# Layer-normalised, adjacency-masked multi-head self-attention with output projection and residual add

A Trainium2 kernel in raw Bass, and a series of changes to it. Each change is traced through the code, then its result is given.

`program` calls only `fast_attention`, which walks eight batches, each as four units of four heads; a unit has 32 score tiles (eight key tiles by four heads). For each tile the PE writes scores to PSUM, the Vector engine adds the mask, the Scalar engine takes `Exp` in place in `ring`, the PE multiplies by `v_sb`, and for key tiles 0 to 5 the Pool engine forms partial row sums. Between the tiles lie chunks, placed by `chunk_slots`, which prepare the next unit's q, k and v, the next batch's normalised input and the previous batch's output. The sync engine issues all DMAs, among them `load_x`, `load_edges` and `restack`. Order between engines comes only from semaphores that hold running totals, with thresholds computed from the batch, unit, tile and chunk numbers; the first and last batches are traced separately and the middle ones run in a `Fori` loop.

## The inputs

The reference program's inputs, by name, type and shape:

~~~text
x: float32 [8, 1024, 512]
adj: int32 [8, 1024, 1024]
L0_gnn_Wq: float32 [512, 512]
L0_gnn_bq: float32 [512]
L0_gnn_Wk: float32 [512, 512]
L0_gnn_bk: float32 [512]
L0_gnn_Wv: float32 [512, 512]
L0_gnn_bv: float32 [512]
L0_gnn_Wo: float32 [512, 512]
L0_gnn_bo: float32 [512]
~~~

## The kernel

This version passes the check below. Parts that the changes do not touch are left out, as marked.

~~~python
import concourse.bass as bass
from concourse import mybir
from contextlib import ExitStack
B, S, D, H, P = 8, 1024, 512, 16, 128
DH = D // H
DC = D // P
QT = S // P
HG = P // DH
SCALE = float(DH) ** -0.5
EPS = 1e-5
MASKED = -1e30
F32 = mybir.dt.float32
I32 = mybir.dt.int32
ALU = mybir.AluOpType
ACT = mybir.ActivationFunctionType
AX = mybir.AxisListType
def general_attention(nc, always, flag, x, adj, Wq, bq, Wk, bk, Wv, bv, Wo, bo, ident, out, scratch):
    qT_s, kT_s, v_s, o_s = scratch
    ctx = ExitStack()
    with ctx:
        def sb(name, shape, dt=F32):
            return ctx.enter_context(nc.sbuf_tensor("g_" + name, shape, dt))
        def sem(name):
            return ctx.enter_context(nc.semaphore("g_" + name))
# ... lines 25 to 48 left out
        ps = ctx.enter_context(nc.psum_tensor("g_ps", [P, 8, 512], F32))
# ... lines 50 to 68 left out
        WEIGHTS = 16 * 9
        TOKT = B * QT
        x_t = x.rearrange("b (t p) d -> (b t) p d", p=P)
        out_t = out.rearrange("b (t p) d -> (b t) p d", p=P)
        v_t = v_s.rearrange("b (t p) d -> (b t) p d", p=P)
        o_t = o_s.rearrange("b (t p) d -> (b t) p d", p=P)
        qk_t = [s.rearrange("b (c p) (t n) -> b t p c n", p=P, n=P) for s in (qT_s, kT_s)]
        block = ctx.enter_context(nc.Block())
        def gated(eng, program):
            if always:
                program()
                return
            wanted = eng.value_load(flag, min_val=0, max_val=1)
            with eng.If(wanted > 0):
                program()
        @block.sync
        def _(sp):
            def program():
                for n, wt in enumerate((Wq, Wk, Wv, Wo)):
                    sp.dma_start(w[n][:], wt.rearrange("(c p) n -> p c n", p=P)).then_inc(loaded, 16)
                for n, bias_ in enumerate((bq, bk)):
                    sp.dma_start(bqk[n][:], bias_).then_inc(loaded, 16)
                sp.dma_start(bv_row[:], bv.partition_broadcast(P)).then_inc(loaded, 16)
                sp.dma_start(bo_row[:], bo.partition_broadcast(P)).then_inc(loaded, 16)
                sp.dma_start(idt[:], ident).then_inc(loaded, 16)
                with sp.Fori(0, B) as b:
                    for t in range(QT):
                        i = b * QT + t
                        sp.dma_start(x_in[:], x_t[bass.ds(i, 1)].rearrange("a p d -> p (a d)")).then_inc(x_loaded, 16)
                        sp.wait_ge(proj_copied, 3 * i + 3)
                        for n in range(2):
                            sp.dma_start(qk_t[n][bass.ds(b, 1), t].rearrange("a p c n -> p (a c) n"), qkT[n][:]).then_inc(qkv_stored, 16)
                        sp.dma_start(v_t[bass.ds(i, 1)].rearrange("a p d -> p (a d)"), v_out[:]).then_inc(qkv_stored, 16)
                sp.wait_ge(qkv_stored, 48 * TOKT)
                with sp.Fori(0, B) as b:
                    sp.dma_start(edges[:], adj[bass.ds(b, 1)].rearrange("a (t p) k -> p (a t) k", p=P)).then_inc(edges_loaded, 16)
                    with sp.Fori(0, H) as h:
                        u = b * H + h
                        sp.dma_start(qT[:], qT_s[bass.ds(b, 1), bass.ds(h * DH, DH)].rearrange("a p n -> p (a n)")).then_inc(head_loaded, 16)
                        sp.dma_start(kT[:], kT_s[bass.ds(b, 1), bass.ds(h * DH, DH)].rearrange("a p n -> p (a n)")).then_inc(head_loaded, 16)
                        sp.dma_start(v[:], v_s[bass.ds(b, 1), :, bass.ds(h * DH, DH)].rearrange("a (t p) n -> p (a t) n", p=P)).then_inc(head_loaded, 16)
                        sp.wait_ge(o_copied, QT * u + QT)
                        sp.dma_start(o_s[bass.ds(b, 1), :, bass.ds(h * DH, DH)].rearrange("a (t p) n -> p (a t) n", p=P), o_h[:]).then_inc(o_stored, 16)
                sp.wait_ge(o_stored, 16 * B * H)
                with sp.Fori(0, TOKT) as i:
                    sp.dma_start(o_in[:], o_t[bass.ds(i, 1)].rearrange("a p d -> p (a d)")).then_inc(o_loaded, 16)
                    sp.dma_start(x_in[:], x_t[bass.ds(i, 1)].rearrange("a p d -> p (a d)")).then_inc(o_loaded, 16)
                    sp.wait_ge(y_done, i + 1)
                    sp.dma_start(out_t[bass.ds(i, 1)].rearrange("a p d -> p (a d)"), y_out[:]).then_inc(y_stored, 16)
                sp.wait_ge(y_stored, 16 * TOKT)
            gated(sp, program)
        @block.vector
        def _(dve):
            def program():
                nc.vector.memset(eps[:], EPS).then_inc(eps_set, 1)
                dve.wait_ge(loaded, WEIGHTS)
                with dve.Fori(0, TOKT) as i:
                    dve.wait_ge(x_loaded, 16 * i + 16)
                    nc.vector.bn_stats(stats[:], x_in[:]).then_inc(stats_ready, 1)
                    dve.wait_ge(stats_ready, i + 1)
                    nc.vector.memset(gap[:], 0.0)
                    nc.vector.bn_aggr(mv[:], stats[:]).then_inc(mv_ready, 1)
                    dve.wait_ge(rstd_ready, i + 1)
                    nc.vector.tensor_scalar(xn[:], x_in[:], mv[:, 0:1], rstd[:], ALU.subtract, ALU.mult).then_inc(xn_ready, 1)
                    dve.wait_ge(proj_ready, i + 1)
                    for n in range(2):
                        for m in range(DC):
                            last = nc.vector.tensor_scalar(qkT[n][:, m, :], ps_q[n][:, m, :], bqk[n][:, m:m + 1], None, ALU.add)
                        last.then_inc(proj_copied, 1)
                    nc.vector.tensor_tensor(v_out[:], ps_v, bv_row[:], ALU.add).then_inc(proj_copied, 1)
                    dve.wait_ge(qkv_stored, 48 * i + 48)
                with dve.Fori(0, B) as b:
                    dve.wait_ge(edges_loaded, 16 * b + 16)
                    nc.vector.tensor_scalar(bias[:], edges[:], 0.0, MASKED, ALU.is_equal, ALU.mult).then_inc(bias_ready, 1)
                    dve.wait_ge(bias_ready, b + 1)
                    nc.vector.memset(gap[:], 0.0)
                    with dve.Fori(0, H) as h:
                        for t in range(QT):
                            n = (b * H + h) * QT + t
                            dve.wait_ge(score_ready, n + 1)
                            nc.vector.tensor_tensor(masked[:], ps_s, bias[:, t, :], ALU.add).then_inc(masked_ready, 1)
                            dve.wait_ge(masked_ready, n + 1)
                            nc.vector.reduce_max(rowmax[:], masked[:], AX.X).then_inc(max_ready, 1)
                            dve.wait_ge(max_ready, n + 1)
                            nc.vector.tensor_scalar(shift[:], rowmax[:], -SCALE, None, ALU.mult).then_inc(shift_ready, 1)
                            dve.wait_ge(probT_ready, n + 1)
                            nc.vector.tensor_copy(probT[:], ps_pt).then_inc(probT_copied, 1)
                            nc.vector.reciprocal(rinv[:], rowsum[:]).then_inc(rinv_ready, 1)
                            dve.wait_ge(rinv_ready, n + 1)
                            dve.wait_ge(o_ready, n + 1)
                            nc.vector.tensor_scalar(o_h[:, t, :], ps_o, rinv[:], None, ALU.mult).then_inc(o_copied, 1)
                        dve.wait_ge(o_stored, 16 * (b * H + h) + 16)
                with dve.Fori(0, TOKT) as i:
                    dve.wait_ge(o_loaded, 32 * i + 32)
                    dve.wait_ge(oT_ready, i + 1)
                    nc.vector.tensor_copy(oT[:], ps_t).then_inc(oT_copied, 1)
                    dve.wait_ge(y_ready, i + 1)
                    nc.vector.tensor_tensor(y[:], ps_y, bo_row[:], ALU.add).then_inc(y_biased, 1)
                    dve.wait_ge(y_biased, i + 1)
                    nc.vector.tensor_tensor(y_out[:], y[:], x_in[:], ALU.add).then_inc(y_done, 1)
                    dve.wait_ge(y_stored, 16 * i + 16)
            gated(dve, program)
        @block.scalar
        def _(act):
            def program():
                act.wait_ge(eps_set, 1)
                with act.Fori(0, TOKT) as i:
                    act.wait_ge(mv_ready, i + 1)
                    nc.scalar.activation(lnv[:], mv[:, 1:2], ACT.Ln, bias=eps[:]).then_inc(ln_ready, 1)
                    act.wait_ge(ln_ready, i + 1)
                    nc.scalar.activation(rstd[:], lnv[:], ACT.Exp, scale=-0.5).then_inc(rstd_ready, 1)
                    act.wait_ge(xT_ready, i + 1)
                    nc.scalar.activation(hT[:], ps_t, ACT.Relu).then_inc(hT_ready, 1)
                with act.Fori(0, B * H) as u:
                    for t in range(QT):
                        n = u * QT + t
                        act.wait_ge(shift_ready, n + 1)
                        nc.scalar.activation(prob[:], masked[:], ACT.Exp, bias=shift[:], scale=SCALE, accum_out=rowsum[:]).then_inc(prob_ready, 1)
            gated(act, program)
        @block.tensor
        def _(pe):
            def program():
                pe.wait_ge(loaded, WEIGHTS)
                with pe.Fori(0, TOKT) as i:
                    pe.wait_ge(xn_ready, i + 1)
                    for c in range(DC):
                        last = nc.tensor.transpose(ps_t[:, c, :], xn[:, c * P:(c + 1) * P], idt[:])
                    last.then_inc(xT_ready, 1)
                    pe.wait_ge(hT_ready, i + 1)
                    for n in range(2):
                        for m in range(DC):
                            for c in range(DC):
                                nc.tensor.matmul(ps_q[n][:, m, :], w[n][:, c, m * P:(m + 1) * P], hT[:, c, :], start=c == 0, stop=c == DC - 1)
                    for c in range(DC):
                        last = nc.tensor.matmul(ps_v, hT[:, c, :], w[2][:, c, :], start=c == 0, stop=c == DC - 1)
                    last.then_inc(proj_ready, 1)
                with pe.Fori(0, B * H) as u:
                    pe.wait_ge(head_loaded, 48 * u + 48)
                    for t in range(QT):
                        n = u * QT + t
                        for half in range(2):
                            last = nc.tensor.matmul(ps[:, 4 + half, :], qT[:, t * P:(t + 1) * P], kT[:, half * 512:(half + 1) * 512], start=True, stop=True)
                        last.then_inc(score_ready, 1)
                        pe.wait_ge(prob_ready, n + 1)
                        for k in range(QT):
                            last = nc.tensor.transpose(ps_pt[:, k, :], prob[:, k * P:(k + 1) * P], idt[:])
                        last.then_inc(probT_ready, 1)
                        pe.wait_ge(probT_copied, n + 1)
                        for k in range(QT):
                            last = nc.tensor.matmul(ps_o, probT[:, k, :], v[:, k, :], start=k == 0, stop=k == QT - 1)
                        last.then_inc(o_ready, 1)
                with pe.Fori(0, TOKT) as i:
                    pe.wait_ge(o_loaded, 32 * i + 32)
                    for c in range(DC):
                        last = nc.tensor.transpose(ps_t[:, c, :], o_in[:, c * P:(c + 1) * P], idt[:])
                    last.then_inc(oT_ready, 1)
                    pe.wait_ge(oT_copied, i + 1)
                    for c in range(DC):
                        last = nc.tensor.matmul(ps_y, oT[:, c, :], w[3][:, c, :], start=c == 0, stop=c == DC - 1)
                    last.then_inc(y_ready, 1)
            gated(pe, program)
F16 = mybir.dt.float16
BF16 = mybir.dt.bfloat16
HALF = 512
UNITS = D // P
STEPS = QT
TILES = STEPS * HG
UP = 64.0
RING = 2 * HG
BOUND_SQ = 36.0 ** 2 * 0.96
PROJ = [("q", 0), ("q", 1), ("k", 0), ("k", 1)]
def chunk_slots(up, first, last):
    if up == 0:
        ys = [] if first else [("y", t) for t in range(QT)]
        at = list(enumerate(PROJ + [("v", 0)])) + [(5 + n, y) for n, y in enumerate(ys)] + [(13, ("v", 1)), (14, ("n", 0))]
    elif up < UNITS - 1:
# ... lines 245 to 250 left out
def chunk_list(up, first, last):
    return [c for _, c in sorted(chunk_slots(up, first, last).items())]
PRO_CHUNKS = [("t", n) for n in range(QT)] + PROJ + [("v", 0), ("v", 1), ("n", 0)]
ALL = "qkvtyn"
SPLIT = "qkt"
def count(kinds, chunks):
    return sum(c[0] in kinds for c in chunks)
def chunks_before(kinds, b, up, first):
    n = count(kinds, PRO_CHUNKS)
    here = sum(count(kinds, chunk_list(k, first, False)) for k in range(up))
    if first:
        return n + here
    zero = sum(count(kinds, chunk_list(k, True, False)) for k in range(UNITS))
    each = sum(count(kinds, chunk_list(k, False, False)) for k in range(UNITS))
    return (b * each + (n + zero - each)) + here
def fast_attention(nc, x, adjT, Wq, bq, Wk, bk, Wv, bv, Wo, bo, ident, headones, rowones, out, flag_out):
    ctx = ExitStack()
    with ctx:
        def sb(name, shape, dt=F32):
            return ctx.enter_context(nc.sbuf_tensor(name, shape, dt))
        def sem(name):
            return ctx.enter_context(nc.semaphore(name))
        w_hi = [sb(f"w{n}_hi", [P, DC, D], F16) for n in "qkvo"]
        w_lo = [sb(f"w{n}_lo", [P, DC, D], F16) for n in "qkvo"]
        WQ, WK, WV, WO = range(4)
        b_in = sb("b_in", [P, 3, DC])
        b_up = sb("b_up", [P, 3, DC])
        bo_row = sb("bo_row", [P, D])
        idt = sb("idt", [P, P])
        head1 = sb("head1", [P, HG], BF16)
        ones = sb("ones", [P, 2, DH])
        eps = sb("eps", [P, 1])
        gap = sb("gap", [P, 1])
        mask = sb("mask", [P, QT, S], BF16)
        edges = sb("edges", [P, S], I32)
        hT_hi, hT_lo = sb("hT_hi", [P, DC, S], F16), sb("hT_lo", [P, DC, S], F16)
        oT_hi, oT_lo = sb("oT_hi", [P, DC, S], F16), sb("oT_lo", [P, DC, S], F16)
        x_in = sb("x_in", [P, 2, D])
        stats, mv = sb("stats", [P, QT, 6]), sb("mv", [P, QT, 2])
        rstd = sb("rstd", [P, QT])
# ... lines 291 to 301 left out
        ps = ctx.enter_context(nc.psum_tensor("ps", [P, 8, HALF], F32))
        BANK_O, BANK_D, BANK_M = 4, 6, 7
        ps_o = ps[:, BANK_O:BANK_O + 2, :].rearrange("p a n -> p (a n)")
        misc = ps[:, BANK_M, :]
        def ps_s(j):
            return ps[:, 2 * (j % 2):2 * (j % 2) + 2, :].rearrange("p a n -> p (a n)")
        names = ("w_loaded_0 w_loaded_1 w_hi_ready w_lo_ready const_ready const_loaded x_loaded_0 x_loaded_1 edges_loaded stack_loaded stored_0 stored_1 "
                 "chunk_ready chunk_act chunk_free score_ready score_masked prob_ready pv_done sum_done den_done "
                 "o_copied ln_done rden_ready o_scaled o_hi_ready o_ready shuffled mask_ready x_stats x_stat_each x_mean ln_var rstd_ready "
                 "x_normed x_biased y_ready norms_ready")
        s = {n: sem(n) for n in names.split()}
        x_loaded = [s["x_loaded_0"], s["x_loaded_1"]]
        w_loaded = [s["w_loaded_0"], s["w_loaded_1"]]
        stored = [s["stored_0"], s["stored_1"]]
        x_t = x.rearrange("b (t p) d -> b t p d", p=P)
        out_t = out.rearrange("b (t p) d -> b t p d", p=P)
        adj_t = adjT.rearrange("b (t p) q -> b t p q", p=P)
        def at(b):
            return bass.ds(b, 1)
        def slot_of(kt, h):
            return kt % 2 * HG + h
        def staging(n):
            return ring[:, 4 * (n % 2):4 * (n % 2) + 2, :].rearrange("p a (c n) -> p (a c) n", n=D)
        def last_base():
            return chunks_before(ALL, B - 1, UNITS - 1, False) + 0
        def unit_no(b, up):
            return b * UNITS + up
        def x_landed(eng, b, first, use, t):
            before = QT if first else b * (3 * QT // 2) + QT // 2
            within = {"y": 0, "s": 0 if first else QT // 2, "n": QT // 2 if first else QT}[use]
            eng.wait_ge(x_loaded[t % 2], 16 * (before + within + t // 2 + 1))
        def chunk_no(b, up, first, last, kind, t):
            return chunks_before(ALL, b, up, first) + chunk_list(up, first, last).index((kind, t))
        def split_no(b, up, first, last, kind, t):
            here = chunk_list(up, first, last)
            return chunks_before(SPLIT, b, up, first) + count(SPLIT, here[:here.index((kind, t))])
        block = ctx.enter_context(nc.Block())
        @block.sync
        def _(sp):
            def load_x(b, t):
                sp.dma_start(x_in[:, t % 2, :], x_t[at(b), t].rearrange("a p d -> p (a d)")).then_inc(x_loaded[t % 2], 16)
            def restack(parity, kind):
                for h in range(HG):
                    for quarter, hl in enumerate({"q": (0, 1, 0, 1), "k": (0, 0, 1, 1)}[kind]):
                        sp.dma_start(stack[kind][quarter * DH:(quarter + 1) * DH, parity, h, :],
                                     part[kind][h * DH:(h + 1) * DH, hl, :]).then_inc(s["stack_loaded"], 16)
            def load_edges(b, t):
                sp.dma_start(edges[:], adj_t[at(b), t].rearrange("a p q -> p (a q)")).then_inc(s["edges_loaded"], 16)
            for n, wt in enumerate((Wq, Wk, Wv, Wo)):
                if n >= 2:
                    sp.wait_ge(s["w_lo_ready"], n - 1)
                sp.dma_start(staging(n), wt.rearrange("(c p) n -> p c n", p=P)).then_inc(w_loaded[n % 2], 16)
                if n == 1:
                    for m, bias in enumerate((bq, bk, bv)):
                        sp.dma_start(b_in[:, m, :], bias).then_inc(s["const_loaded"], 16)
                    sp.dma_start(bo_row[:], bo.partition_broadcast(P)).then_inc(s["const_loaded"], 16)
                    sp.dma_start(idt[:], ident).then_inc(s["const_loaded"], 16)
                    sp.dma_start(head1[:], headones).then_inc(s["const_loaded"], 16)
                    sp.dma_start(ones[:], rowones).then_inc(s["const_loaded"], 16)
            for t in range(QT):
                if t >= 2:
                    sp.wait_ge(s["x_stats"], t - 1)
                load_x(0, t)
            for t in range(QT):
# ... lines 366 to 369 left out
                load_x(0, t)
                if t:
                    sp.wait_ge(s["mask_ready"], t)
                load_edges(0, t)
            for n, kind in enumerate("qk"):
                sp.wait_ge(s["chunk_free"], QT + 2 * n + 2)
                restack(0, kind)
            def graph(b, first, last):
                for up in range(UNITS):
                    U = unit_no(b, up)
                    slots = chunk_slots(up, first, last)
                    for m in range(2 * STEPS):
                        kind, t = slots.get(m, (" ", 0))
                        if up == 0 and not first:
                            if m < 2:
                                sp.wait_ge(s["chunk_ready"], chunks_before(ALL, b, 0, first) - len(PROJ) - 3 - 1 + m)
                                load_x(b - 1, m)
                            if kind == "y":
                                sp.wait_ge(s["y_ready"], (b - 1) * QT + t + 1)
                                sp.dma_start(out_t[at(b - 1), t].rearrange("a p d -> p (a d)"), y_out[:, t % 2, :]).then_inc(stored[t % 2], 16)
                                if t < QT - 2:
                                    load_x(b - 1, t + 2)
                        if kind in "qk" and t == 1:
                            sp.wait_ge(s["chunk_free"], chunk_no(b, up, first, last, kind, t) + 1)
                            restack((up + 1) % 2, kind)
                        if last:
                            continue
                        if up == 1 and m < 2:
                            if not first:
                                sp.wait_ge(s["y_ready"], b * QT - 1 + m)
                            else:
                                sp.wait_ge(s["chunk_ready"], QT - 1 + m)
                            load_x(b + 1, m)
                        if up == 2 and m < QT - 2:
                            sp.wait_ge(s["x_stats"], (b + 1) * QT + m + 1)
                            load_x(b + 1, m + 2)
                        if up == 2 and QT <= m < QT + 2:
                            sp.wait_ge(s["x_stats"], (b + 1) * QT + m - 1)
                            load_x(b + 1, m - QT)
                        if up == 2 and m == 2 * STEPS - 1:
                            sp.wait_ge(s["mask_ready"], (b + 1) * QT)
                            load_edges(b + 1, 0)
                        if up == UNITS - 1 and m % 2 == 0 and m:
                            sp.wait_ge(s["mask_ready"], (b + 1) * QT + m // 2)
                            load_edges(b + 1, m // 2)
                        if kind == "t" and t < QT - 2:
                            sp.wait_ge(s["chunk_ready"], chunk_no(b, up, first, last, "t", t) + 1)
                            load_x(b + 1, t + 2)
            graph(0, True, False)
            with sp.Fori(1, B - 1) as b:
                graph(b, False, False)
            graph(B - 1, False, True)
            for t in range(QT):
                if t < 2:
                    sp.wait_ge(s["y_ready"], (B - 1) * QT - 1 + t)
                    load_x(B - 1, t)
            for t in range(QT):
                sp.wait_ge(s["y_ready"], (B - 1) * QT + t + 1)
                sp.dma_start(out_t[B - 1, t], y_out[:, t % 2, :]).then_inc(stored[t % 2], 16)
                if t < QT - 2:
# ... lines 430 to 433 left out
        def _(pe):
            def chunk(b, up, first, last, kind, t, hg):
                n = chunk_no(b, up, first, last, kind, t)
                emit_chunk(n, split_no(b, up, first, last, "k", 1) if kind == "n" else None, kind, t, hg, b, up)
            def emit_chunk(n, splits, kind, t, hg, b, up):
                if kind == "t":
                    pe.wait_ge(s["x_normed"], (b + 1) * QT + t + 1)
                if kind == "y":
                    pe.wait_ge(s["o_ready"], UNITS * b)
                if kind == "n":
                    pe.wait_ge(s["chunk_act"], splits + 1)
                if not (isinstance(n, int) and n == 0):
                    pe.wait_ge(s["chunk_free"], n)
                cols = slice(hg * P, (hg + 1) * P)
                if kind == "t":
# ... lines 449 to 473 left out
                                                 start=k + c == 0, stop=k == 2 and c == DC - 1)
                i.then_inc(s["chunk_ready"], 1)
            def scores(U, up, j):
                kt, h = divmod(j, HG)
                T = U * TILES + j
                if j == 0:
                    pe.wait_ge(s["stack_loaded"], 16 * 2 * HG * 4 * (U + 1))
                if not (isinstance(T, int) and T < 2):
                    pe.wait_ge(s["score_masked"], T - 1)
                for half in range(2):
                    i = nc.tensor.matmul(ps[:, 2 * (j % 2) + half, :], stack["k"][:, up % 2, h, kt * P:(kt + 1) * P],
                                         stack["q"][:, up % 2, h, half * HALF:(half + 1) * HALF], start=True, stop=True)
                i.then_inc(s["score_ready"], 1)
            def pv(U, up, kt, half, very_first):
                if half == 0:
                    pe.wait_ge(s["prob_ready"], U * TILES + HG * (kt + 1))
                if kt == 0 and half == 0 and not very_first:
                    pe.wait_ge(s["o_copied"], 2 * U)
                for h in range(HG):
                    i = nc.tensor.matmul(ps[h * DH:(h + 1) * DH, BANK_O + half, :], v_sb[:, up % 2, kt, h * DH:(h + 1) * DH],
# ... lines 494 to 506 left out
            def tail(U, up, m):
                if m in (0, 2):
                    pv(U, up, STEPS - 1, m // 2, False)
                if m == 1:
                    pe.wait_ge(s["sum_done"], 16 * U + 16)
                    den(in_acc, False, False)
                if m == 3:
                    den(in_ring(STEPS - 1), False, True)
            def graph(b, first, last):
                for up in range(UNITS):
                    U = unit_no(b, up)
                    slots = chunk_slots(up, first, last)
                    for j in range(TILES):
                        kt, h = divmod(j, HG)
                        if j + 1 < TILES:
                            scores(U, up, j + 1)
                        elif not (last and up == UNITS - 1):
                            scores(U + 1, up + 1, 0)
                        if kt == 0 and not (first and up == 0):
                            tail(U - 1, (up + 1) % 2, j)
                        if kt and h % 2 == 0:
                            pv(U, up, kt - 1, h // 2, first and up == 0)
                        if kt == 4 and h == 3:
                            if not (first and up == 0):
                                pe.wait_ge(s["ln_done"], U)
                            pe.wait_ge(s["sum_done"], 16 * U + 8)
                            den(in_acc, True, False)
                        if kt == 7 and h == 3:
                            den(in_ring(STEPS - 2), False, False)
                        if j % 2 == 1 and j // 2 in slots:
                            kind, t = slots[j // 2]
                            chunk(b, up, first, last, kind, t, (up + 1) % UNITS)
            pe.wait_ge(s["const_loaded"], 16 * 7)
            for n, (kind, t) in enumerate(PRO_CHUNKS):
                if n == 0:
                    pe.wait_ge(s["w_lo_ready"], 4)
                emit_chunk(n, count(SPLIT, PRO_CHUNKS) - 1, kind, t, 0, -1, 0)
            scores(0, 0, 0)
            graph(0, True, False)
            with pe.Fori(1, B - 1) as b:
                graph(b, False, False)
            graph(B - 1, False, True)
            U = B * UNITS - 1
# ... lines 550 to 555 left out
        def _(act):
            def exp(U, j):
                act.wait_ge(s["score_masked"], U * TILES + j + 1)
                r = ring[:, slot_of(*divmod(j, HG)), :]
                nc.scalar.activation(r, r, ACT.Exp, scale=SCALE / UP / UP).then_inc(s["prob_ready"], 1)
            def chunk(n, kind, t, up, hg, restacked, normed, spare):
                act.wait_ge(s["chunk_ready"], n + 1)
                half = slice(t * HALF, (t + 1) * HALF)
                if kind == "t":
                    nc.scalar.activation(hT_hi[:, :, t * P:(t + 1) * P], misc.rearrange("p (c n) -> p c n", n=P), ACT.Relu).then_inc(s["chunk_act"], 1)
                elif kind in "qk":
                    j = "qk".index(kind)
                    if normed is not None:
                        act.wait_ge(s["chunk_ready"], normed)
                    nc.scalar.activation(squares[:, j, half], misc, ACT.Square, bias=b_in[:, j, hg:hg + 1], scale=1 / UP)
                    if restacked is not None:
                        act.wait_ge(s["stack_loaded"], restacked)
                    nc.scalar.activation(part[kind][:, 0, half], misc, ACT.Identity, bias=b_up[:, j, hg:hg + 1]).then_inc(s["chunk_act"], 1)
                elif kind == "v":
                    if spare is not None:
                        act.wait_ge(s["pv_done"], spare)
                    nc.scalar.activation(v_sb[:, (up + 1) % 2, t * QT // 2:(t + 1) * QT // 2, :],
                                         misc.rearrange("p (c n) -> p c n", n=P), ACT.Copy).then_inc(s["chunk_free"], 1)
            def copy_o(U, half):
                if half == 0 and not (isinstance(U, int) and U == 0):
                    act.wait_ge(s["o_ready"], U)
                act.wait_ge(s["pv_done"], 16 * U + 15 + half)
                nc.scalar.activation(o_raw[:, half * HALF:(half + 1) * HALF], ps[:, BANK_O + half, :], ACT.Copy).then_inc(s["o_copied"], 1)
            def reciprocal(U):
                act.wait_ge(s["den_done"], 4 * U + 4)
                nc.scalar.activation(rden[:], ps[:, BANK_D, :], ACT.Ln).then_inc(s["ln_done"], 1)
                act.wait_ge(s["ln_done"], U + 1)
                nc.scalar.activation(rden[:], rden[:], ACT.Exp, scale=-1.0).then_inc(s["rden_ready"], 1)
            def o_high(U, c, y_read):
                act.wait_ge(s["o_scaled"], U + 1)
                if y_read is not None:
                    act.wait_ge(s["chunk_ready"], y_read)
                nc.scalar.activation(oT_hi[:, c, :], o_raw[:], ACT.Identity, bias=b_up[:, 2, c:c + 1]).then_inc(s["o_hi_ready"], 1)
            def rstds(g):
                act.wait_ge(s["x_mean"], g + 1)
                nc.scalar.activation(rstd[:], mv[:, :, 1], ACT.Ln, bias=eps[:]).then_inc(s["ln_var"], 1)
                act.wait_ge(s["ln_var"], g + 1)
                nc.scalar.activation(rstd[:], rstd[:], ACT.Exp, scale=-0.5).then_inc(s["rstd_ready"], 1)
            def graph(b, first, last):
                for up in range(UNITS):
                    U = unit_no(b, up)
                    slots = chunk_slots(up, first, last)
                    for j in range(TILES):
                        exp(U, j)
                        if not (first and up == 0):
                            if j in (1, 3):
                                copy_o(U - 1, j // 2)
                            if j == 4:
                                reciprocal(U - 1)
                            if j == 8:
                                y_read = None
                                if up == 1 and not first:
                                    y_read = chunk_no(b, 0, first, last, "y", QT - 1) + 1
                                o_high(U - 1, (up - 1) % UNITS, y_read)
                        if up == 2 and j == 24 and not last:
                            rstds(b + 1)
                        if j % 2 == 0 and j // 2 - 1 in slots:
                            kind, t = slots[j // 2 - 1]
                            if kind in "qkvt":
                                normed = restacked = spare = None
                                if kind in "qk":
                                    normed = chunk_no(b, up, first, last, "q", 0)
                                    restacked = 16 * 2 * HG * 4 * (U + 1)
                                if kind == "v" and not (first and up == 0):
                                    spare = 16 * U
                                chunk(chunk_no(b, up, first, last, kind, t), kind, t, up, (up + 1) % UNITS, restacked, normed, spare)
            nc.scalar.preload_act_table_set("natural_log_exp_and_others")
            for n in range(4):
                act.wait_ge(w_loaded[n % 2], 16 * (n // 2 + 1))
                nc.scalar.activation(w_hi[n][:], staging(n), ACT.Copy, scale=UP).then_inc(s["w_hi_ready"], 1)
            act.wait_ge(s["const_ready"], 4)
            rstds(0)
            for n, (kind, t) in enumerate(PRO_CHUNKS):
# ... lines 634 to 639 left out
            U = B * UNITS - 1
# ... lines 641 to 645 left out
        def _(dve):
# ... lines 647 to 700 left out
            def to_mask(g, kt):
                dve.wait_ge(s["edges_loaded"], 16 * (g * QT + kt + 1))
                nc.vector.tensor_scalar(mask[:, kt, :], edges[:], 0.0, MASKED, ALU.is_equal, ALU.mult).then_inc(s["mask_ready"], 1)
            def spread(U):
                dve.wait_ge(s["rden_ready"], U + 1)
# ... lines 706 to 708 left out
            def scale_o(U):
                dve.wait_ge(s["shuffled"], 2 * U + 2)
                dve.wait_ge(s["o_copied"], 2 * U + 2)
                nc.vector.tensor_tensor(o_raw[:], o_raw[:], rden_all[:], ALU.mult).then_inc(s["o_scaled"], 1)
            def o_low(U, c):
                dve.wait_ge(s["o_hi_ready"], U + 1)
                nc.vector.scalar_tensor_tensor(out=oT_lo[:, c, :], in0=o_raw[:], scalar=b_up[:, 2, c:c + 1], in1=oT_hi[:, c, :],
                                               op0=ALU.add, op1=ALU.subtract).then_inc(s["o_ready"], 1)
            def graph(b, first, last):
                for up in range(UNITS):
                    U = unit_no(b, up)
                    slots = chunk_slots(up, first, last)
                    for j in range(TILES):
                        kt, h = divmod(j, HG)
                        if up == 0 and j == 0:
                            dve.wait_ge(s["mask_ready"], (b + 1) * QT)
                        masked(U, j, first and up == 0)
                        if not (first and up == 0):
                            if j == 6:
                                spread(U - 1)
                            if j == 7:
                                scale_o(U - 1)
                            if j == 9:
                                o_low(U - 1, (up - 1) % UNITS)
                        if up == 2 and not last:
                            if j % 2 == 1 and j < 2 * QT:
                                statistic(b, first, b + 1, j // 2)
                            if j == 21:
                                means(b + 1)
                        if up == UNITS - 1 and not last:
                            if j % 2 == 0 and j < 2 * QT:
                                normalise(b, first, b + 1, j // 2)
                            if h == HG - 1:
                                dve.wait_ge(s["score_masked"], U * TILES + j + 1)
                                to_mask(b + 1, kt)
                        if j % 2 == 1 and (j - 3) // 2 in slots and j >= 3:
                            kind, t = slots[(j - 3) // 2]
                            if kind != "v":
                                n = chunk_no(b, up, first, last, kind, t)
                                ns = split_no(b, up, first, last, kind, t)
                                chunk(n, ns, kind, t, (up + 1) % UNITS, b - 1 if kind == "y" else None, None)
            nc.vector.memset(eps[:], EPS).then_inc(s["const_ready"], 1)
            nc.vector.memset(norms[:], 0.0).then_inc(s["const_ready"], 1)
            for n in range(4):
                dve.wait_ge(s["w_hi_ready"], n + 1)
                nc.vector.scalar_tensor_tensor(out=w_lo[n][:], in0=staging(n), scalar=UP, in1=w_hi[n][:], op0=ALU.mult, op1=ALU.subtract)\
                    .then_inc(s["w_lo_ready"], 1)
            dve.wait_ge(s["const_loaded"], 16 * 7)
            nc.vector.tensor_scalar(b_up[:], b_in[:], UP, None, ALU.mult).then_inc(s["const_ready"], 1)
            nc.vector.memset(gap[:], 0.0).then_inc(s["const_ready"], 1)
            dve.wait_ge(s["const_ready"], 4)
            for t in range(QT):
                statistic(None, True, 0, t)
# ... lines 762 to 772 left out
            U = B * UNITS - 1
            spread(U)
            scale_o(U)
            o_low(U, UNITS - 1)
            base = last_base()
            for t in range(QT):
                chunk(base + t, None, "y", t, 0, B - 1, None)
        @block.gpsimd
        def _(pool):
            def sums(U, kt, h, very_first):
                group, k = divmod(kt, 3)
                pool.wait_ge(s["prob_ready"], U * TILES + HG * kt + h + 1)
                if k == 1 and h == 0:
                    if group == 1:
                        pool.wait_ge(s["den_done"], 4 * U + 1)
                    elif not very_first:
                        pool.wait_ge(s["den_done"], 4 * U - 1)
                first = ring[:, slot_of(kt - 1, h), :] if k == 1 else acc[:, h, :]
                nc.gpsimd.tensor_tensor(acc[:, h, :], first, ring[:, slot_of(kt, h), :], ALU.add).then_inc(s["sum_done"], 1)
            def bias_x(b, first, g, t):
                if b is None:
                    pool.wait_ge(x_loaded[t % 2], 16 * (B * (3 * QT // 2) - QT // 2 + t // 2 + 1))
                else:
                    x_landed(pool, b, first, "y", t)
                nc.gpsimd.tensor_tensor(x_in[:, t % 2, :], x_in[:, t % 2, :], bo_row[:], ALU.add).then_inc(s["x_biased"], 1)
            def graph(b, first, last):
                for up in range(UNITS):
                    U = unit_no(b, up)
                    for kt in range(STEPS):
                        if up == 0 and not first:
                            for t in {1: (0, 1), 2: (), 3: (2,), 4: (3, 4), 5: (5, 6), 6: (7,)}.get(kt, ()):
                                bias_x(b, first, b - 1, t)
                        if kt in (1, 2, 4, 5):
                            for h in range(HG):
                                sums(U, kt, h, first and up == 0)
            pool.wait_ge(s["const_loaded"], 16 * 7)
            graph(0, True, False)
            with pool.Fori(1, B - 1) as b:
                graph(b, False, False)
            graph(B - 1, False, True)
            for t in range(QT):
                bias_x(None, False, B - 1, t)
def program(nc, x, adjT, Wq, bq, Wk, bk, Wv, bv, Wo, bo, ident, headones, rowones, out):
    fast_attention(nc, x, adjT, Wq, bq, Wk, bk, Wv, bv, Wo, bo, ident, headones, rowones, out, None)
def kernel(x, adj, L0_gnn_Wq, L0_gnn_bq, L0_gnn_Wk, L0_gnn_bk, L0_gnn_Wv, L0_gnn_bv, L0_gnn_Wo, L0_gnn_bo):
    import numpy as np
    import concourse.bacc as bacc
    from concourse.bass_utils import run_bass_kernel_spmd
    nc = bacc.Bacc("TRN2", target_bir_lowering=False, num_devices=1)
    heads = np.arange(P)[:, None] // DH == np.arange(HG)
    rows = np.broadcast_to(np.arange(DH) % 2 == np.arange(2)[:, None], (P, 2, DH))
    arrays = {
        "x": x, "adjT": np.swapaxes(np.asarray(adj), 1, 2),
        "Wq": L0_gnn_Wq, "bq": np.asarray(L0_gnn_bq).reshape(DC, P).T, "Wk": L0_gnn_Wk, "bk": np.asarray(L0_gnn_bk).reshape(DC, P).T,
        "Wv": L0_gnn_Wv, "bv": np.asarray(L0_gnn_bv).reshape(DC, P).T, "Wo": L0_gnn_Wo, "bo": L0_gnn_bo,
        "ident": np.eye(P, dtype=np.float32), "headones": heads.astype(mybir.dt.np(BF16)), "rowones": rows.astype(np.float32),
    }
    arrays = {n: np.ascontiguousarray(a) for n, a in arrays.items()}
    args = [nc.dram_tensor(n, a.shape, mybir.dt.from_np(a.dtype), kind="ExternalInput").ap() for n, a in arrays.items()]
    out = nc.dram_tensor("out", (B, S, D), F32, kind="ExternalOutput").ap()
    program(nc, *args, out)
    r = run_bass_kernel_spmd(nc, [arrays], core_ids=[0])
    return r.results[0]["out"]
~~~

## The check

Each version is built for the chip and then run in the instruction-level simulator with its race detector on. The run must end, and the outputs must be finite and agree with the reference within bounds. A version can fail by a data race (a PSUM bank conflict among them), a semaphore race, a deadlock, NaN or inf, wrong values, a read of memory that it has not written, or a refusal by the build. The simulator fills memory that was never written with NaN and refuses most reads of bytes that still belong to an earlier tile.

## Change 1, to the kernel above

This one passes the check and is taken as given; a later change starts from it.

~~~diff
--- before.py
+++ after.py
@@ -235,6 +235,10 @@
 TILES = STEPS * HG
 UP = 64.0
 RING = 2 * HG
+W_MAX = 120.0 / UP
+LIM_W, LIM_B, LIM_N, LIM_QK = 0, 4, 5, 5 + 2 * HG
+LIMITS = LIM_QK + HG
+RMAX = bass.bass_isa.ReduceOp.max
 BOUND_SQ = 36.0 ** 2 * 0.96
 PROJ = [("q", 0), ("q", 1), ("k", 0), ("k", 1)]
 def chunk_slots(up, first, last):
~~~

## Change 2, to the kernel above

~~~diff
--- before.py
+++ after.py
@@ -739,7 +739,6 @@
                             if j % 2 == 0 and j < 2 * QT:
                                 normalise(b, first, b + 1, j // 2)
                             if h == HG - 1:
-                                dve.wait_ge(s["score_masked"], U * TILES + j + 1)
                                 to_mask(b + 1, kt)
                         if j % 2 == 1 and (j - 3) // 2 in slots and j >= 3:
                             kind, t = slots[(j - 3) // 2]
~~~

The Vector engine no longer waits on `score_masked` before `to_mask(b + 1, kt)` in the last unit of a batch. Two things are to be checked: whether the reads of `mask[:, kt, :]` by `masked` for all heads are ordered before `to_mask` overwrites that slice, and whether `load_edges` still refills `edges` only after the previous `to_mask` has read it.

In the last unit of a batch the Vector engine runs `masked(U, j, first and up == 0)` for j = 0 to 31, with `kt, h = divmod(j, HG)` and HG = 4. At j = 3 the `normalise` branch is off because j is odd, so `to_mask(b + 1, 0)` follows `masked(U, 3, ...)` directly. The first reads `mask[:, 0, :]` and the second writes it. The deleted line waited for `score_masked` at `U * TILES + j + 1`, the count that this very tile posts.

What remains is the `edges_loaded` wait inside `to_mask`, which counts DMAs into `edges` and does not cover the read of `mask` by `masked(U, 3, ...)`. The Trainium skill's page "VectorE: DVE Perf Modes" calls the drain between Vector operations a start-to-start gap, not a data-visibility fence. Nothing orders the fourth head's read before the overwrite.

For kt of 1 and up, `load_edges(b + 1, m // 2)` still waits for `mask_ready` at `(b + 1) * QT + m // 2`, posted by the `to_mask` of slice `m // 2 - 1`. The refill is ordered; the mask slice races with its reader.

Verdict: it fails with a data race.

Result: the version failed with a data race.

~~~text
RaceCondition: Single-core race (core 0)
WRITE(mask) without proper synchronization with prior op READ(mask) which is DVE instruction #198, but this WRITE is only synchronized with DVE instructions through #195.
Prior Instruction I-8465 : DVE TensorTensor wait:S[score_ready]>=100 out=[dt.float32@ring_set+3072:[[8192, 128], [1, 1024]]] in=[dt.float32@ps_set+1024:[[4096, 128], [1, 1024]], dt.bfloat16@mask_set:[[8192, 128], [1, 1024]]] op=AluOpType.add  update:S[score_masked]++1
[cut]
~~~

## Change 3, to the kernel above

~~~diff
--- before.py
+++ after.py
@@ -791,7 +791,7 @@
                 nc.gpsimd.tensor_tensor(acc[:, h, :], first, ring[:, slot_of(kt, h), :], ALU.add).then_inc(s["sum_done"], 1)
             def bias_x(b, first, g, t):
                 if b is None:
-                    pool.wait_ge(x_loaded[t % 2], 16 * (B * (3 * QT // 2) - QT // 2 + t // 2 + 1))
+                    pool.wait_ge(x_loaded[t % 2], 16 * (B * (3 * QT // 2) + t // 2 + 1 - QT // 2 - QT // 2))
                 else:
                     x_landed(pool, b, first, "y", t)
                 nc.gpsimd.tensor_tensor(x_in[:, t % 2, :], x_in[:, t % 2, :], bo_row[:], ALU.add).then_inc(s["x_biased"], 1)
~~~

The closing `bias_x` calls get a rewritten `x_loaded` threshold that subtracts `QT // 2` twice where it was subtracted once. Two things are to be checked: whether the new count is reached only when the final `load_x(B - 1, t)` has landed in `x_in[:, t % 2, :]`, and whether the in-place add of `bo_row` is ordered after every earlier use of that slot.

Each slot of `x_in` has its own semaphore, `x_loaded[t % 2]`, and each `load_x` adds 16. By `x_landed`, 7 * 12 + 4 = 88 loads per slot precede the `y` loads of the last graph. That graph issues eight of those, four per slot, and `if last:` skips the others. The closing `load_x(B - 1, 0)` is therefore load 93 of slot 0.

The rewritten threshold is 16 * (96 + t // 2 + 1 - 8) = 16 * (89 + t // 2). The Pool engine's `bias_x(b, first, b - 1, t)` calls in the last graph already waited for exactly these counts, up to 16 * 92. The closing waits are met beforehand, so at t = 0 the add reads slot 0 while nothing ties it to load 93.

The in-place write has no other guard, since `bias_x` waits on nothing else. At t = 2 the count 16 * 90 is also long met, so slot 0 can be added to again straight away. That is a second fault, but the t = 0 call comes first and already races with the incoming DMA.

Verdict: it fails with a data race.

Result: the version failed with a data race.

~~~text
RaceCondition: Single-core race (core 0)
READ(x_in) without proper synchronization with prior op WRITE(x_in) that updates x_loaded_0 to 1488, but this READ only waited on x_loaded_0 >= 1472. The prior op is SDMA packets on HWDGE queue of SP (qSPDynamicHW) engines 0,1,2,3,4,5,6,7,8,9,10,11,12,13,14,15 (#1339 on engine 0).
Prior Instruction I-846 :  SP DMACopy wait:S[y_ready]>=55 out=[dt.float32@x_in_set:[[1024, 128], [1, 512]]] in=[dt.float32@x_set+3670016:[[512, 128], [1, 512]]] queue=qSPDynamicHW mode=Copy oob_is_err=True cce_op=AluOpType.bypass single_packet=False ant_dge_precooked=True  update:S[x_loaded_0]+=16
[cut]
~~~

## Change 4, on top of change 1

This one passes the check and is taken as given; a later change starts from it.

~~~diff
--- before.py
+++ after.py
@@ -14,7 +14,7 @@
 ALU = mybir.AluOpType
 ACT = mybir.ActivationFunctionType
 AX = mybir.AxisListType
-def general_attention(nc, always, flag, x, adj, Wq, bq, Wk, bk, Wv, bv, Wo, bo, ident, out, scratch):
+def general_attention(nc, flag, x, adj, Wq, bq, Wk, bk, Wv, bv, Wo, bo, ident, out, scratch):
     qT_s, kT_s, v_s, o_s = scratch
     ctx = ExitStack()
     with ctx:
@@ -75,9 +75,6 @@
         qk_t = [s.rearrange("b (c p) (t n) -> b t p c n", p=P, n=P) for s in (qT_s, kT_s)]
         block = ctx.enter_context(nc.Block())
         def gated(eng, program):
-            if always:
-                program()
-                return
             wanted = eng.value_load(flag, min_val=0, max_val=1)
             with eng.If(wanted > 0):
                 program()
@@ -267,7 +264,7 @@
     zero = sum(count(kinds, chunk_list(k, True, False)) for k in range(UNITS))
     each = sum(count(kinds, chunk_list(k, False, False)) for k in range(UNITS))
     return (b * each + (n + zero - each)) + here
-def fast_attention(nc, x, adjT, Wq, bq, Wk, bk, Wv, bv, Wo, bo, ident, headones, rowones, out, flag_out):
+def fast_attention(nc, x, adjT, Wq, bq, Wk, bk, Wv, bv, Wo, bo, ident, headones, rowones, out, flag):
     ctx = ExitStack()
     with ctx:
         def sb(name, shape, dt=F32):
@@ -285,6 +282,8 @@
         ones = sb("ones", [P, 2, DH])
         eps = sb("eps", [P, 1])
         gap = sb("gap", [P, 1])
+        limits = sb("limits", [P, LIMITS])
+        largest = sb("largest", [P, 1])
         mask = sb("mask", [P, QT, S], BF16)
         edges = sb("edges", [P, S], I32)
         hT_hi, hT_lo = sb("hT_hi", [P, DC, S], F16), sb("hT_lo", [P, DC, S], F16)
@@ -312,7 +311,7 @@
         names = ("w_loaded_0 w_loaded_1 w_hi_ready w_lo_ready const_ready const_loaded x_loaded_0 x_loaded_1 edges_loaded stack_loaded stored_0 stored_1 "
                  "chunk_ready chunk_act chunk_free score_ready score_masked prob_ready pv_done sum_done den_done "
                  "o_copied ln_done rden_ready o_scaled o_hi_ready o_ready shuffled mask_ready x_stats x_stat_each x_mean ln_var rstd_ready "
-                 "x_normed x_biased y_ready norms_ready")
+                 "x_normed x_biased y_ready limits_ready limits_everywhere verdict_step")
         s = {n: sem(n) for n in names.split()}
         x_loaded = [s["x_loaded_0"], s["x_loaded_1"]]
         w_loaded = [s["w_loaded_0"], s["w_loaded_1"]]
@@ -734,6 +733,13 @@
                                 scale_o(U - 1)
                             if j == 9:
                                 o_low(U - 1, (up - 1) % UNITS)
+                        if first and up == 0 and j in (12, 14, 16, 18):
+                            n = (j - 12) // 2
+                            nc.vector.tensor_reduce(limits[:, LIM_W + n:LIM_W + n + 1], w_hi[n][:], AX.XY, ALU.max, apply_absolute_value=True)\
+                                .then_inc(s["limits_ready"], 1)
+                        if first and up == 0 and j == 20:
+                            nc.vector.tensor_reduce(limits[:, LIM_B:LIM_B + 1], b_up[:, 2, :], AX.X, ALU.max, apply_absolute_value=True)\
+                                .then_inc(s["limits_ready"], 1)
                         if up == 2 and not last:
                             if j % 2 == 1 and j < 2 * QT:
                                 statistic(b, first, b + 1, j // 2)
@@ -781,6 +787,17 @@
             base = last_base()
             for t in range(QT):
                 chunk(base + t, None, "y", t, 0, B - 1, None)
+            nc.vector.tensor_reduce(limits[:, LIM_N:LIM_QK].rearrange("p (j h) -> p j h", j=2), norms[:].rearrange("p (j t h) -> p j h t", j=2, t=QT),
+                                    AX.X, ALU.max).then_inc(s["limits_ready"], 1)
+            dve.wait_ge(s["limits_everywhere"], 1)
+            nc.vector.scalar_tensor_tensor(out=limits[:, LIM_QK:LIMITS], in0=limits[:, LIM_N:LIM_N + HG], scalar=SCALE * SCALE,
+                                           in1=limits[:, LIM_N + HG:LIM_QK], op0=ALU.mult, op1=ALU.mult).then_inc(s["verdict_step"], 1)
+            nc.vector.tensor_scalar(limits[:, LIM_W:LIM_W + 4], limits[:, LIM_W:LIM_W + 4], BOUND_SQ / (W_MAX * UP), None, ALU.mult)\
+                .then_inc(s["verdict_step"], 1)
+            dve.wait_ge(s["verdict_step"], 2)
+            nc.vector.reduce_max(largest[:], limits[:], AX.X).then_inc(s["verdict_step"], 1)
+            dve.wait_ge(s["verdict_step"], 3)
+            nc.vector.tensor_scalar(flag[:], largest[0:1, :], BOUND_SQ, None, ALU.is_gt).then_inc(s["verdict_step"], 1)
         @block.gpsimd
         def _(pool):
             def sums(U, kt, h, very_first):
@@ -816,8 +833,14 @@
             graph(B - 1, False, True)
             for t in range(QT):
                 bias_x(None, False, B - 1, t)
-def program(nc, x, adjT, Wq, bq, Wk, bk, Wv, bv, Wo, bo, ident, headones, rowones, out):
-    fast_attention(nc, x, adjT, Wq, bq, Wk, bk, Wv, bv, Wo, bo, ident, headones, rowones, out, None)
+            pool.wait_ge(s["limits_ready"], 6)
+            nc.gpsimd.partition_all_reduce(limits[:, 0:LIM_QK], limits[:, 0:LIM_QK], P, RMAX).then_inc(s["limits_everywhere"], 1)
+def program(nc, x, adj, adjT, Wq, bq, Wk, bk, Wv, bv, bv_cols, Wo, bo, ident, headones, rowones, out):
+    scratch = [nc.dram_tensor(n, shape, F32, kind="Internal").ap()
+               for n, shape in (("qT_s", [B, D, S]), ("kT_s", [B, D, S]), ("v_s", [B, S, D]), ("o_s", [B, S, D]))]
+    with nc.sbuf_tensor("flag", [1, 1], I32) as flag:
+        fast_attention(nc, x, adjT, Wq, bq, Wk, bk, Wv, bv_cols, Wo, bo, ident, headones, rowones, out, flag)
+        general_attention(nc, flag[0:1, 0:1], x, adj, Wq, bq, Wk, bk, Wv, bv, Wo, bo, ident, out, scratch)
 def kernel(x, adj, L0_gnn_Wq, L0_gnn_bq, L0_gnn_Wk, L0_gnn_bk, L0_gnn_Wv, L0_gnn_bv, L0_gnn_Wo, L0_gnn_bo):
     import numpy as np
     import concourse.bacc as bacc
@@ -826,9 +849,9 @@
     heads = np.arange(P)[:, None] // DH == np.arange(HG)
     rows = np.broadcast_to(np.arange(DH) % 2 == np.arange(2)[:, None], (P, 2, DH))
     arrays = {
-        "x": x, "adjT": np.swapaxes(np.asarray(adj), 1, 2),
+        "x": x, "adj": adj, "adjT": np.swapaxes(np.asarray(adj), 1, 2),
         "Wq": L0_gnn_Wq, "bq": np.asarray(L0_gnn_bq).reshape(DC, P).T, "Wk": L0_gnn_Wk, "bk": np.asarray(L0_gnn_bk).reshape(DC, P).T,
-        "Wv": L0_gnn_Wv, "bv": np.asarray(L0_gnn_bv).reshape(DC, P).T, "Wo": L0_gnn_Wo, "bo": L0_gnn_bo,
+        "Wv": L0_gnn_Wv, "bv": L0_gnn_bv, "bv_cols": np.asarray(L0_gnn_bv).reshape(DC, P).T, "Wo": L0_gnn_Wo, "bo": L0_gnn_bo,
         "ident": np.eye(P, dtype=np.float32), "headones": heads.astype(mybir.dt.np(BF16)), "rowones": rows.astype(np.float32),
     }
     arrays = {n: np.ascontiguousarray(a) for n, a in arrays.items()}
~~~

## Change 5, on top of change 4

~~~diff
--- before.py
+++ after.py
@@ -231,6 +231,7 @@
 STEPS = QT
 TILES = STEPS * HG
 UP = 64.0
+STACKED = 16 * 2 * P // DH
 RING = 2 * HG
 W_MAX = 120.0 / UP
 LIM_W, LIM_B, LIM_N, LIM_QK = 0, 4, 5, 5 + 2 * HG
@@ -264,7 +265,7 @@
     zero = sum(count(kinds, chunk_list(k, True, False)) for k in range(UNITS))
     each = sum(count(kinds, chunk_list(k, False, False)) for k in range(UNITS))
     return (b * each + (n + zero - each)) + here
-def fast_attention(nc, x, adjT, Wq, bq, Wk, bk, Wv, bv, Wo, bo, ident, headones, rowones, out, flag):
+def fast_attention(nc, x, adjT, Wq, bq, Wk, bk, Wv, bv, Wo, bo, ident, headones, rowones, out, parts, flag):
     ctx = ExitStack()
     with ctx:
         def sb(name, shape, dt=F32):
@@ -308,7 +309,7 @@
         misc = ps[:, BANK_M, :]
         def ps_s(j):
             return ps[:, 2 * (j % 2):2 * (j % 2) + 2, :].rearrange("p a n -> p (a n)")
-        names = ("w_loaded_0 w_loaded_1 w_hi_ready w_lo_ready const_ready const_loaded x_loaded_0 x_loaded_1 edges_loaded stack_loaded stored_0 stored_1 "
+        names = ("w_loaded_0 w_loaded_1 q_stored k_stored w_hi_ready w_lo_ready const_ready const_loaded x_loaded_0 x_loaded_1 edges_loaded stack_loaded stored_0 stored_1 "
                  "chunk_ready chunk_act chunk_free score_ready score_masked prob_ready pv_done sum_done den_done "
                  "o_copied ln_done rden_ready o_scaled o_hi_ready o_ready shuffled mask_ready x_stats x_stat_each x_mean ln_var rstd_ready "
                  "x_normed x_biased y_ready limits_ready limits_everywhere verdict_step")
@@ -343,11 +344,13 @@
         def _(sp):
             def load_x(b, t):
                 sp.dma_start(x_in[:, t % 2, :], x_t[at(b), t].rearrange("a p d -> p (a d)")).then_inc(x_loaded[t % 2], 16)
-            def restack(parity, kind):
-                for h in range(HG):
-                    for quarter, hl in enumerate({"q": (0, 1, 0, 1), "k": (0, 0, 1, 1)}[kind]):
-                        sp.dma_start(stack[kind][quarter * DH:(quarter + 1) * DH, parity, h, :],
-                                     part[kind][h * DH:(h + 1) * DH, hl, :]).then_inc(s["stack_loaded"], 16)
+            def store_parts(kind):
+                sp.dma_start(parts[kind], part[kind][:]).then_inc(s[kind + "_stored"], 16)
+            def load_stack(U, parity, kind):
+                sp.wait_ge(s[kind + "_stored"], 16 * (U + 1))
+                for quarter, hl in enumerate({"q": (0, 1, 0, 1), "k": (0, 0, 1, 1)}[kind]):
+                    sp.dma_start(stack[kind][quarter * DH:(quarter + 1) * DH, parity, :, :],
+                                 parts[kind][:, hl, :].rearrange("(h p) n -> p h n", h=HG)).then_inc(s["stack_loaded"], 16)
             def load_edges(b, t):
                 sp.dma_start(edges[:], adj_t[at(b), t].rearrange("a p q -> p (a q)")).then_inc(s["edges_loaded"], 16)
             for n, wt in enumerate((Wq, Wk, Wv, Wo)):
@@ -376,7 +379,9 @@
                 load_edges(0, t)
             for n, kind in enumerate("qk"):
                 sp.wait_ge(s["chunk_free"], QT + 2 * n + 2)
-                restack(0, kind)
+                store_parts(kind)
+            for kind in "qk":
+                load_stack(0, 0, kind)
             def graph(b, first, last):
                 for up in range(UNITS):
                     U = unit_no(b, up)
@@ -392,9 +397,11 @@
                                 sp.dma_start(out_t[at(b - 1), t].rearrange("a p d -> p (a d)"), y_out[:, t % 2, :]).then_inc(stored[t % 2], 16)
                                 if t < QT - 2:
                                     load_x(b - 1, t + 2)
+                        if slots.get(m - 1) in (("q", 1), ("k", 1)):
+                            load_stack(U + 1, (up + 1) % 2, slots[m - 1][0])
                         if kind in "qk" and t == 1:
                             sp.wait_ge(s["chunk_free"], chunk_no(b, up, first, last, kind, t) + 1)
-                            restack((up + 1) % 2, kind)
+                            store_parts(kind)
                         if last:
                             continue
                         if up == 1 and m < 2:
@@ -480,7 +487,7 @@
                 kt, h = divmod(j, HG)
                 T = U * TILES + j
                 if j == 0:
-                    pe.wait_ge(s["stack_loaded"], 16 * 2 * HG * 4 * (U + 1))
+                    pe.wait_ge(s["stack_loaded"], STACKED * (U + 1))
                 if not (isinstance(T, int) and T < 2):
                     pe.wait_ge(s["score_masked"], T - 1)
                 for half in range(2):
@@ -572,7 +579,7 @@
                         act.wait_ge(s["chunk_ready"], normed)
                     nc.scalar.activation(squares[:, j, half], misc, ACT.Square, bias=b_in[:, j, hg:hg + 1], scale=1 / UP)
                     if restacked is not None:
-                        act.wait_ge(s["stack_loaded"], restacked)
+                        act.wait_ge(s[kind + "_stored"], restacked)
                     nc.scalar.activation(part[kind][:, 0, half], misc, ACT.Identity, bias=b_up[:, j, hg:hg + 1]).then_inc(s["chunk_act"], 1)
                 elif kind == "v":
                     if spare is not None:
@@ -623,7 +630,7 @@
                                 normed = restacked = spare = None
                                 if kind in "qk":
                                     normed = chunk_no(b, up, first, last, "q", 0)
-                                    restacked = 16 * 2 * HG * 4 * (U + 1)
+                                    restacked = 16 * (U + 1)
                                 if kind == "v" and not (first and up == 0):
                                     spare = 16 * U
                                 chunk(chunk_no(b, up, first, last, kind, t), kind, t, up, (up + 1) % UNITS, restacked, normed, spare)
@@ -838,8 +845,9 @@
 def program(nc, x, adj, adjT, Wq, bq, Wk, bk, Wv, bv, bv_cols, Wo, bo, ident, headones, rowones, out):
     scratch = [nc.dram_tensor(n, shape, F32, kind="Internal").ap()
                for n, shape in (("qT_s", [B, D, S]), ("kT_s", [B, D, S]), ("v_s", [B, S, D]), ("o_s", [B, S, D]))]
+    parts = {c: nc.dram_tensor(c + "_parts", [P, 2, S], F16, kind="Internal").ap() for c in "qk"}
     with nc.sbuf_tensor("flag", [1, 1], I32) as flag:
-        fast_attention(nc, x, adjT, Wq, bq, Wk, bk, Wv, bv_cols, Wo, bo, ident, headones, rowones, out, flag)
+        fast_attention(nc, x, adjT, Wq, bq, Wk, bk, Wv, bv_cols, Wo, bo, ident, headones, rowones, out, parts, flag)
         general_attention(nc, flag[0:1, 0:1], x, adj, Wq, bq, Wk, bk, Wv, bv, Wo, bo, ident, out, scratch)
 def kernel(x, adj, L0_gnn_Wq, L0_gnn_bq, L0_gnn_Wk, L0_gnn_bk, L0_gnn_Wv, L0_gnn_bv, L0_gnn_Wo, L0_gnn_bo):
     import numpy as np
~~~

The per-head SBUF copies of `restack` become one store of `part[kind]` to DRAM by `store_parts`, followed later by four loads in `load_stack`. Two things are to be checked: whether every `load_stack` has finished reading `parts[kind]` before the next `store_parts` overwrites it, and whether `stack_loaded` reaches `STACKED * (U + 1)` exactly when both stacks for `scores` have landed.

In unit U the sync engine reaches `store_parts(kind)` after waiting for `chunk_free` at `chunk_no(b, up, first, last, kind, t) + 1`. The PE emits that chunk inside unit U, behind `scores(U, up, 0)`, which passed the wait for `STACKED * (U + 1)`. The Trainium skill's page "TensorE: Matmul & The Clock Gate" has matmuls complete in program order. A freed chunk therefore means that unit U's stack loads have landed, and `parts[kind]` may be overwritten. In the other direction `load_stack` waits for `16 * (U + 1)` on `q_stored` or `k_stored`: the prologue's store plus one per earlier unit. The Scalar engine waits for the same count before it rewrites `part[kind]` in unit U, so no earlier store is still reading it.

A `load_stack` issues four DMAs of 16, so 64 per kind and 128 per unit; `STACKED` is 16 * 2 * 128 // 32 = 128. The Scalar loop serves slots `j // 2 - 1`, at most 14, so the call under `slots.get(m - 1)` always falls at an m up to 15. Unit U + 1's loads follow a chunk of unit U, when `scores(U, up, 0)` is already past its wait. No later increment can fill the count early, so 128 * (U + 1) means all eight loads.

Verdict: it passes the check.

Result: the version passed the check.

## Change 6, to the kernel above

~~~diff
--- before.py
+++ after.py
@@ -540,7 +540,7 @@
             for n, (kind, t) in enumerate(PRO_CHUNKS):
                 if n == 0:
                     pe.wait_ge(s["w_lo_ready"], 4)
-                emit_chunk(n, count(SPLIT, PRO_CHUNKS) - 1, kind, t, 0, -1, 0)
+                emit_chunk(n, count(SPLIT, PRO_CHUNKS) - 3, kind, t, 0, -1, 0)
             scores(0, 0, 0)
             graph(0, True, False)
             with pe.Fori(1, B - 1) as b:
~~~

For the prologue's `("n", 0)` chunk, the `splits` argument of `emit_chunk` drops by two, lowering its `chunk_act` wait from 12 to 10. Two things are to be checked: whether the Scalar writes to `squares` for both `k` chunks are complete before that chunk's matmuls read them, and whether `chunk_free` can reach `n` only after those `k` chunks are done on the Scalar engine.

`PRO_CHUNKS` holds eight t chunks, q0, q1, k0, k1, two v chunks and `("n", 0)`: the k chunks are numbers 10 and 11, the v chunks 12 and 13, the n chunk 14. The Scalar engine posts `chunk_act` once per t, q or k chunk, so a count of ten is complete with `("q", 1)`. The writes to `squares[:, 1, half]` for both k chunks are left to the other wait in `emit_chunk`.

That wait is `pe.wait_ge(s["chunk_free"], n)` with n = 14. Fourteen chunks stand before this one, each released once, so it needs the release of number 13, `("v", 1)`. The Scalar engine posts that itself, on the `ACT.Copy` into `v_sb`. This copy waits for `chunk_ready` at 14, hence for the PE's chunk 13, which waited for `chunk_free` at 13 and so for the `("v", 0)` copy.

Both copies stand behind the k chunks' `ACT.Square` and `ACT.Identity` in the Scalar program, and the Scalar queue is strict FIFO. The old wait rested on that order too, since `chunk_act` is posted by the `ACT.Identity` behind each `ACT.Square`. When `chunk_free` reads 14, the squares are finished.

Verdict: it passes the check.

Result: the version passed the check.
